# A change to a kernel

A Trainium2 kernel in raw Bass for eight cores. Each change is traced through the code before it is run; then its result is given, and at the end why.

## The inputs

From the reference program:

~~~python
kernel_name = 'mk_seq_postln_d1_jaxref_r8_8a362b'
~~~

The reference program's inputs, by name, type and shape, before any split over the cores:

~~~text
L0_attn_x: float32 [16, 512, 128]
L0_attn_Wq: float32 [128, 128]
L0_attn_bq: float32 [128]
L0_attn_Wk: float32 [128, 128]
L0_attn_bk: float32 [128]
L0_attn_Wv: float32 [128, 128]
L0_attn_bv: float32 [128]
L0_attn_Wo: float32 [128, 128]
L0_attn_bo: float32 [128]
L0_attn_Wks: float32 [128]
L0_attn_bks: float32 []
L0_ffn_gate_w: float32 [8, 128]
L0_ffn_w1: float32 [8, 128, 128]
L0_ffn_w2: float32 [8, 128, 128]
L0_ffn_w3: float32 [8, 128, 128]
L0_ffn_w1s: float32 [1, 128, 128]
L0_ffn_w2s: float32 [1, 128, 128]
L0_ffn_w3s: float32 [1, 128, 128]
~~~

## The kernel

This version passes the check below. Parts that the changes do not touch are left out, as marked.

~~~python
from contextlib import ExitStack
import numpy as np
import concourse.bass as bass
from concourse import mybir
ALU = mybir.AluOpType
ACT = mybir.ActivationFunctionType
F32 = mybir.dt.float32
BF16 = mybir.dt.bfloat16
F32R = mybir.dt.float32r
AX_X = mybir.AxisListType.X
CORES = 8
P = 128
BATCH, T, C = 16, 512, 128
SEQS = BATCH // CORES
HEADS = 16
HS = C // HEADS
KEEP = 64
QB = 64
NBLK = T // QB
NCAND = NBLK - 1
TURNS = SEQS * NBLK
EXPERTS = 8
NE = EXPERTS + 1
HIDDEN = 128
TILES = T // P
UNITS = 2
UT = SEQS * TILES // UNITS
UTOK = UT * P
SCALE = 1.0 / HS ** 0.5
EPS = 1e-5
MASKED = -1e30
KVS = 2 * C + 1
HALVES = 2
SLOTS = HEADS // HALVES
PAIRS = SLOTS // 2
GRP = 4
VW = C + 2 * HS
VRING = 3
KRING = 3
SHARED = EXPERTS
ORDER = [SHARED] + list(range(EXPERTS))
N_UP = UNITS * NE
BIG = -MASKED
CONST_PARTS = [("ident", P), ("before", P), ("seen", P), ("future", P), ("future0", P), ("minus_same", P),
# ... lines 45 to 64 left out
def post_ln_layer(nc, x, x_t, wq_t, bq, w_kvs, b_kvs, wo_t, bo, gate_t, w1, w3, w2, consts, out):
    gate_dram = nc.dram_tensor("gate_dram", (UNITS, EXPERTS, UTOK), F32, kind="Internal").ap()
    with ExitStack() as ctx:
        def sb(name, shape, dt=F32):
            return ctx.enter_context(nc.sbuf_tensor(name, shape, dt))
        def bank(name):
            return ctx.enter_context(nc.psum_tensor(name, [P, 512], F32))
        def sem(name):
            return ctx.enter_context(nc.semaphore(name))
# ... lines 74 to 97 left out
        wo2 = sb("wo2", [P, 2, C])
# ... lines 99 to 104 left out
        xn_sb = sb("xn_sb", [P, SEQS, TILES, C])
# ... lines 106 to 122 left out
        probs = sb("probs", [P, 2, HEADS, QB])
        rden = sb("rden", [P, 2, QB])
        attn = sb("attn", [P, SEQS, 2, 2, QB])
        z1 = sb("z1", [P, UNITS, UT, C])
        stats = sb("stats", [P, 2, UT, 6])
        mv = sb("mv", [P, 2, UT, 2])
        var = sb("var", [P, 2, UT])
        rstd = sb("rstd", [P, 2, UT])
        eps = sb("eps", [P, UT])
        warm = sb("warm", [P, UT])
        minus_half = sb("minus_half", [P, UT])
        x1 = sb("x1", [P, UNITS, UT, C])
# ... lines 135 to 146 left out
        gate_b = [sb("gate_b", [P, EXPERTS, UTOK]),
                  qbd_bf[:].rearrange("p s k j q -> p (s k j q)").bitcast(F32).rearrange("p (e t) -> p e t", e=EXPERTS)]
# ... lines 149 to 152 left out
        xe = sb("xe", [P, 2, UTOK])
        halves_of_x = q_hl[:].rearrange("p s k v q -> p s (k v q)").rearrange("p s (w t) -> p s w t", w=2)
        x_hi, x_lo = halves_of_x[:, :, 0, :], halves_of_x[:, :, 1, :]
        tanh_g = probs[:, 0].rearrange("p h q -> p (h q)").rearrange("p (b t) -> p b t", t=UTOK)
        hid = probs[:, 1].rearrange("p h q -> p (h q)").rearrange("p (b t) -> p b t", t=UTOK)
        z2 = z1
        y_sb = xn_sb[:].rearrange("p s t c -> p (s t) c").rearrange("p (u j) c -> p u j c", j=UT)
# ... lines 160 to 162 left out
        bank_o = bank("bank_o")
        bank_m = bank("bank_m")
# ... lines 165 to 167 left out
        xt_in = [sem(f"xt_in{s}") for s in range(SEQS)]
        xn_in = sem("xn_in")
        gate_out = sem("gate_out")
        gate_in = [sem("gate_in0"), sem("gate_in1")]
        y_out = sem("y_out")
        q_done, kv_done, tp_done, count_done = sem("q_done"), sem("kv_done"), sem("tp_done"), sem("count_done")
        a_done, b_done, o_done, y_done = sem("a_done"), sem("b_done"), sem("o_done"), sem("y_done")
# ... lines 175 to 179 left out
        bq_in, qbd_zeroed, wq_ready, wkvs_ready = sem("bq_in"), sem("qbd_zeroed"), sem("wq_ready"), sem("wkvs_ready")
        bias_ready, bias_new_zeroed, bias_new_ready = sem("bias_ready"), sem("bias_new_zeroed"), sem("bias_new_ready")
        x1t_ready, lexp_ready, gate_rows_ready = sem("x1t_ready"), sem("lexp_ready"), sem("gate_rows_ready")
        tanh_done, x_hi_ready, w_hi_ready = sem("tanh_done"), sem("x_hi_ready"), sem("w_hi_ready")
        wo2_ready = sem("wo2_ready")
        tables_ready, ones_zeroed = sem("tables_ready"), sem("ones_zeroed")
        qbf_ready, qhi_ready, q_lo_done = sem("qbf_ready"), sem("qhi_ready"), sem("q_lo_done")
        kvs_ready, ties_done, beats_ready = sem("kvs_ready"), sem("ties_done"), sem("beats_ready")
        perm_ready, mask_ready, max_ready = sem("perm_ready"), sem("mask_ready"), sem("max_ready")
        rden_done, attn_ready, z1_ready = sem("rden_done"), sem("attn_ready"), sem("z1_ready")
        stats_done, mv_ready, x1_ready = sem("stats_done"), sem("mv_ready"), sem("x1_ready")
        gate_step, lsub_ready, gate_ready = sem("gate_step"), sem("lsub_ready"), sem("gate_ready")
        gated_done, hid_ready, x_lo_ready = sem("gated_done"), sem("hid_ready"), [sem("x_lo_ready0"), sem("x_lo_ready1")]
        z2_ready, stats2_done, mv2_ready, y_ready = sem("z2_ready"), sem("stats2_done"), sem("mv2_ready"), sem("y_ready")
        half_set, vals_zeroed = sem("half_set"), sem("vals_zeroed")
        kt_lo_ready, kt_hi_ready, vals_ready = sem("kt_lo_ready"), sem("kt_hi_ready"), sem("vals_ready")
        weighted, res_ready, w_lo_ready = sem("weighted"), sem("res_ready"), sem("w_lo_ready")
        var_done, rstd_ready = sem("var_done"), sem("rstd_ready")
        var2_done, rstd2_ready, xe_ready = sem("var2_done"), sem("rstd2_ready"), sem("xe_ready")
        N_WQ, N_WEIGHTS = 2, 5
        GATES_FIRST = 2
        HALF_ROWS = [slice(P // HALVES * g, P // HALVES * (g + 1)) for g in range(HALVES)]
        FIRST = 2
        SPREAD = 16 * SLOTS
        ZEROING = 3
        W_PIECE = NE // 3
        W_PIECES = [(w, slice(e, e + W_PIECE)) for w in range(2) for e in range(0, NE, W_PIECE)]
        W_HI_AT, W_LO_AT = 7, 8
        BY_POOL = (6,)
        def wait(eng, s, count):
            if count > 0:
                eng.wait_ge(s, count)
        def turn_of(i):
            return i % SEQS, i // SEQS
        def cand_of(k):
            return max(k, 1)
        def nth(s, c):
            return SEQS * (c - 1) + s + 1
        def by_head_dim(ap):
            return ap.rearrange("p (g s d) -> p g d s", g=HALVES, s=SLOTS)
        def in_rows(ap):
            return ap.rearrange("p (g d s) -> p g d s", g=HALVES, s=SLOTS)
        def slot_rows(h):
            return slice(h, P, SLOTS)
        def nth_tile(s, t):
            return SEQS * t + s + 1
        def place(s, t):
            half = TILES // UNITS
            return t // half, half * s + t % half
        def mask_of(s, k):
            return mask0[:] if k == 0 else mask[:, s, k - 1, :]
        def banks_of(n):
            return bank_a if n % 2 == 0 else bank_b
        def x_of(n):
            return x1t[:, n // NE, :] if n % NE == 0 else xe[:, n % 2, :]
        block = ctx.enter_context(nc.Block())
        @block.sync
        def _(sp):
            sp.dma_start(xt_sb[:, 0, :], x_t[0]).then_inc(xt_in[0], 16)
            sp.dma_start(wkvs_in_sb[:], w_kvs).then_inc(wkvs_in, 16)
            sp.dma_start(table[:], consts).then_inc(table_in, 16)
            sp.dma_start(xt_sb[:, 1, :], x_t[1]).then_inc(xt_in[1], 16)
            for s in range(SEQS):
                sp.dma_start(xn_sb[:, s], x[s].rearrange("(t p) c -> p t c", p=P)).then_inc(xn_in, 16)
            sp.wait_ge(qbd_zeroed, ZEROING)
            for s in range(SEQS):
                sp.wait_ge(q_ready, s + 1)
                for h in range(SLOTS):
                    sp.dma_start(qbd_bf[slot_rows(h), s, FIRST:NBLK, h, :],
                                 q_bf[slot_rows(h), s, FIRST * QB:T].rearrange("p (k q) -> p k q", q=QB)
                                 ).then_inc(spread_bf_in[s], 16)
                sp.wait_ge(q_lo_done, s + 1)
                for h in range(SLOTS):
                    sp.dma_start(qbd_hl[slot_rows(h), s, FIRST:NBLK, :, h, :].rearrange("p k v q -> p (k v) q").bitcast(F32),
                                 q_hl[slot_rows(h), s, FIRST:NBLK].rearrange("p k v q -> p (k v) q").bitcast(F32)
                                 ).then_inc(spread_hl_in[s], 16)
            for dst, src in [(wo_in, wo_t), (gate_w[:], gate_t), (w_in[:, 0], w1), (w_in[:, 1], w3), (w2_sb[:], w2)]:
                sp.dma_start(dst, src).then_inc(weights_in, 16)
            for u in range(UNITS):
                sp.wait_ge(gate_rows_ready, u + 1)
                sp.dma_start(gate_dram[u], gate_rows[:]).then_inc(gate_out, 16)
                sp.wait_ge(gate_out, 16 * u + 16)
                if u == 0:
                    sp.wait_ge(w_lo_ready, len(W_PIECES))
                    sp.wait_ge(wo2_ready, 1)
                else:
                    sp.wait_ge(a_done, HALVES * TURNS)
                for part, e in enumerate((slice(0, GATES_FIRST), slice(GATES_FIRST, EXPERTS))):
                    sp.dma_start(gate_b[u][:, e, :].rearrange("p e t -> p (e t)"),
                                 gate_dram[u, e].rearrange("e t -> (e t)").partition_broadcast(P)
                                 ).then_inc(gate_in[part], 16)
            half = TILES // UNITS
            for u in range(UNITS):
                sp.wait_ge(y_ready, u + 1)
                for s in range(SEQS):
                    sp.dma_start(out[s].rearrange("(t p) c -> p t c", p=P)[:, half * u:half * (u + 1), :],
                                 y_sb[:, u, half * s:half * (s + 1), :]).then_inc(y_out, 16)
            sp.wait_ge(y_out, 16 * UNITS * SEQS)
        @block.gpsimd
        def _(pool):
# ... lines 280 to 287 left out
            def spread_lo(s):
                shape = [P, FIRST, SLOTS, QB]
                pool.tensor_tensor(
                    qbd_hl[:, s, 0:FIRST, 1], q_hl[:, s, 0:FIRST, 1].unsqueeze(2).to_broadcast(shape),
                    tables["head"].unsqueeze(1).unsqueeze(3).to_broadcast(shape), ALU.mult).then_inc(qlo_ready, 1)
            def chosen(s, c):
                pool.wait_ge(beats_ready, nth(s, c))
                wait(pool, kv_done, nth(s, c) - 1 if c > 1 else s)
                pool.tensor_scalar(perm[:], tables["slot"], wins[:], None, ALU.is_equal).then_inc(perm_ready, 1)
# ... lines 297 to 312 left out
            def weigh(i):
                pool.wait_ge(exp_done, HALVES * i + 2)
                e = probs[0:QB, i % 2]
                pool.tensor_tensor(e, e, tables["times"][0:QB, :].unsqueeze(1).to_broadcast([QB, HEADS, QB]),
                                   ALU.mult).then_inc(weighted, 1)
            def inverse_deviation(u, sets, moments_ready, added, ready):
                pool.wait_ge(moments_ready, u + 1)
                pool.tensor_tensor(var[:, sets], mv[:, sets, :, 1], eps[:], ALU.add).then_inc(added, 1)
                pool.wait_ge(added, u + 1)
                pool.tensor_tensor(rstd[:, sets], var[:, sets], minus_half[:], ALU.pow).then_inc(ready, 1)
            def scale_x(n):
                u, e = n // NE, n % NE
                if e == 0:
                    return
                if e in (1, 1 + GATES_FIRST):
                    pool.wait_ge(gate_in[0 if e == 1 else 1], 16 * u + 16)
                wait(pool, x_lo_ready[n % 2], n // 2)
                pool.tensor_tensor(x_of(n), x1t[:, u, :], gate_b[u][:, ORDER[e], :], ALU.mult).then_inc(xe_ready, 1)
            def lower_x(n):
                pool.wait_ge(x_hi_ready, n + 1)
                pool.tensor_tensor(x_lo[:, n % 2, :], x_of(n), x_hi[:, n % 2, :], ALU.subtract).then_inc(x_lo_ready[n % 2], 1)
            pool.wait_ge(table_in, 16)
            def begin(s):
                pool.wait_ge(q_lo_done, s + 1)
                spread_lo(s)
                spread_values(s, 1)
            begin(0)
            for i in range(TURNS + 2):
# ... lines 341 to 351 left out
                if i in (3, 4):
                    pool.wait_ge(bo_in, 16)
                    pool.wait_ge(xn_in, 16 * SEQS)
                    pool.tensor_tensor(xn_sb[:, i - 3], xn_sb[:, i - 3], bo_sb[:].unsqueeze(1).to_broadcast([P, TILES, C]),
                                       ALU.add).then_inc(res_ready, 1)
                if 0 <= i - W_LO_AT < len(W_PIECES):
                    w, of = W_PIECES[i - W_LO_AT]
                    pool.wait_ge(w_hi_ready, i - W_LO_AT + 1)
                    pool.tensor_tensor(w_lo[:, w, of, :], w_in[:, w, of, :], w_hi[:, w, of, :], ALU.subtract).then_inc(w_lo_ready, 1)
                if i == 11:
                    inverse_deviation(0, 0, mv_ready, var_done, rstd_ready)
            for n in range(N_UP):
                if n == 4:
                    inverse_deviation(1, 0, mv_ready, var_done, rstd_ready)
                if n == NE + 4:
                    inverse_deviation(0, 1, mv2_ready, var2_done, rstd2_ready)
                scale_x(n)
                if n - 1 in BY_POOL:
                    lower_x(n - 1)
            inverse_deviation(1, 1, mv2_ready, var2_done, rstd2_ready)
        @block.tensor
        def _(pe):
            def mm(out_, lhs, rhs, start=True, stop=True):
                return pe.matmul(out_, lhs, rhs, start=start, stop=stop, skip_group_check=True)
            m_read = [q_lo_done, 0]
            def use_bank_m(reader, count_after):
                wait(pe, *m_read)
                m_read[:] = reader, count_after
            def turn_bq():
                pe.wait_ge(bq_row_ready, 2)
                mm(bank_o[:, 0:1], bq_row[:], ones_row[:]).then_inc(bq_done, 1)
            def queries(s):
                pe.wait_ge(xt_in[s], 16)
                use_bank_m(q_lo_done, s + 1)
                mm(bank_m[:], wq_sb[:], xt_sb[:, s, :]).then_inc(q_done, 1)
            def project(s, c):
                if c == 1:
                    pe.wait_ge(xt_in[s], 16)
                    mm(bank_kv[s][:, 0:KVS], xt_sb[:, s, 0:P], wkvs_sb[:]).then_inc(kv_done, 1)
                    return
                pe.wait_ge(mask_ready, nth(s, c - 1))
                mm(bank_kv[s][KEEP:P, 0:KVS], xt_sb[:, s, QB * c:QB * (c + 1)], wkvs_sb[:])
                pe.wait_ge(perm_ready, nth(s, c - 1))
                mm(bank_kv[s][0:KEEP, 0:KVS], perm[:], kvs[:, s, (c - 1) % 2, :]).then_inc(kv_done, 1)
            def turn(s, c):
                pe.wait_ge(kvs_ready, nth(s, c))
                pe.transpose(bank_kv[s][:, 3 * P:4 * P], kvs[:, s, c % 2, 2 * C:KVS].to_broadcast([P, P]), ident)
                use_bank_m(kt_lo_ready, nth(s, c))
                pe.transpose(bank_m[:, 0:P], kvs[:, s, c % 2, 0:C], ident).then_inc(tp_done, 1)
            def count(s, c):
                pe.wait_ge(beats_ready, nth(s, c))
                mm(bank_kv[s][:, 3 * P:4 * P], seen_bf[:], beats[:], stop=False)
                mm(bank_kv[s][:, 3 * P:4 * P], ident_bf[:], future_bf[:], start=False).then_inc(count_done, 1)
# ... lines 405 to 450 left out
            def values(i):
                s, k = turn_of(i)
                c = cand_of(k)
                wait(pe, attn_ready, i)
                pe.wait_ge(vals_ready, nth(s, c))
                pe.wait_ge(exp_done, HALVES * i + 2)
                if k == 0:
                    pe.wait_ge(weighted, s + 1)
                for col in range(2):
                    for r in range(2):
                        for g in range(GRP):
                            rows = slice(32 * g, 32 * g + 32)
                            lhs = ones_pair[:, r, :] if col else vals[:, s, c % VRING, C * r + 32 * g:C * r + 32 * g + 32]
                            h = 4 * g + 2 * r
                            last = mm(bank_o[rows, P * col:P * (col + 1)], lhs,
                                      probs[:, i % 2, h:h + 2, :].rearrange("p h q -> p (h q)"),
                                      start=col == 0 and r == 0, stop=r == 1)
                last.then_inc(o_done, 1)
            def project_out(s, t):
                n = nth_tile(s, t)
                pe.wait_ge(attn_ready, SEQS * (2 * t + 1) + s + 1)
                if n == 1:
                    pe.wait_ge(wo2_ready, 1)
                use_bank_m(z1_ready, n)
                for h in range(2):
                    last = mm(bank_m[:, 0:C], attn[:, s, h].rearrange("p k q -> p (k q)"), wo2[:, h, :],
                              start=h == 0, stop=h == 1)
                last.then_inc(y_done, 1)
            def turn_x1(u):
                pe.wait_ge(x1_ready, u + 1)
                use_bank_m(x1t_ready, u + 1)
                for t in range(UT):
                    last = pe.transpose(bank_m[:, t * P:(t + 1) * P], x1[:, u, t, :], ident)
                last.then_inc(x1t_done, 1)
            def gate_logits(u):
                use_bank_m(lsub_ready, u + 1)
                for t in range(UT):
                    last = mm(bank_m[:, EXPERTS * t:EXPERTS * (t + 1)], x1t[:, u, t * P:(t + 1) * P], gate_w[:])
                last.then_inc(logit_done, 1)
            def turn_gates(u):
                pe.wait_ge(gate_ready, u + 1)
                use_bank_m(gate_rows_ready, u + 1)
                for t in range(UT):
                    last = pe.transpose(bank_m[0:EXPERTS, t * P:(t + 1) * P], gate[:, t, :], ident)
                last.then_inc(gatet_done, 1)
            def up(n):
                e = ORDER[n % NE]
                if n == 0:
                    pe.wait_ge(max_ready, HALVES * TURNS)
                    pe.wait_ge(w_lo_ready, len(W_PIECES))
                elif n == 1:
                    pe.wait_ge(exp_done, HALVES * TURNS)
                else:
                    pe.wait_ge(hid_ready, n - 1)
                pe.wait_ge(x_lo_ready[n % 2], n // 2 + 1)
                hi, lo = x_hi[:, n % 2, :], x_lo[:, n % 2, :]
                for w, (bank_, done) in enumerate(zip(banks_of(n), (g_done, u_done))):
                    mm(bank_[:], w_hi[:, w, e, :], hi, stop=False)
                    mm(bank_[:], w_hi[:, w, e, :], lo, start=False, stop=False)
                    mm(bank_[:], w_lo[:, w, e, :], hi, start=False).then_inc(done, 1)
            def down(n):
                u, e = n // NE, n % NE
                pe.wait_ge(hid_ready, n + 1)
                if e == 0:
                    pe.wait_ge(mask_ready, nth(SEQS - 1, NCAND))
                    pe.wait_ge(kt_lo_ready, nth(SEQS - 1, NCAND))
                for t in range(UT):
                    last = mm(bank_kv[u][:, t * C:(t + 1) * C], hid[:, n % 2, t * P:(t + 1) * P], w2_sb[:, ORDER[e], :],
                              start=e == 0 and t == 0, stop=e == NE - 1)
                if e == NE - 1:
                    last.then_inc(ffn_done, 1)
# ... lines 522 to 530 left out
            for i in range(TURNS + 2):
# ... lines 532 to 548 left out
                    turn(1, 1)
                if i < TURNS and k + 2 <= NCAND:
                    project(s, k + 2)
                if i >= TURNS:
                    up(i - TURNS)
                if i == 12:
                    turn_x1(0)
                if i == 13:
                    gate_logits(0)
                if i >= 2:
                    values(i - 2)
            project_out(0, TILES - 1)
            for n in range(N_UP):
                if 2 <= n + 1 < N_UP:
                    up(n + 1)
                if n == 0:
                    project_out(1, TILES - 1)
                down(n)
                if n == 2:
                    turn_x1(1)
                if n == 3:
                    gate_logits(1)
                if n == 5:
                    turn_gates(1)
        @block.scalar
        def _(act):
# ... lines 575 to 587 left out
            def queries(s):
                act.wait_ge(q_done, s + 1)
                act.activation(q_bf[:, s], bank_m[:], ACT.Identity, bias=bq_sb[:])
                act.activation(q_hl[:, s, :, 0, :], bank_m[:].rearrange("p (k q) -> p k q", q=QB), ACT.Identity,
                               bias=bq_sb[:]).then_inc(q_ready, 1)
            def keys(s, c):
                act.wait_ge(tp_done, nth(s, c))
                if c > KRING:
                    act.wait_ge(b_done, HALVES * (SEQS * (c - KRING) + s + 1))
                act.activation(kt_hi[:, s, c % KRING, :], bank_m[:, 0:P], ACT.Copy).then_inc(kt_hi_ready, 1)
                act.activation(kt_bf[:, s, c % KRING, :], bank_m[:, 0:P], ACT.Copy).then_inc(kt_ready, 1)
            def masks(s, c):
                act.wait_ge(count_done, nth(s, c))
                act.activation(mask[:, s, c - 1, :], bank_kv[s][:, 3 * P:4 * P], ACT.Relu, bias=too_many[:],
                               scale=BIG).then_inc(mask_ready, 1)
            def exps(i, g):
                act.wait_ge(b_done, HALVES * i + g + 1)
                act.activation(probs[:, i % 2, SLOTS * g:SLOTS * (g + 1)].rearrange("p h q -> p (h q)"),
                               bank_b[g][:], ACT.Exp, scale=SCALE).then_inc(exp_done, 1)
            def copy_x1t(u):
                act.wait_ge(x1t_done, u + 1)
                act.wait_ge(kv_done, nth(SEQS - 1, NCAND))
                act.activation(x1t[:, u], bank_m[:], ACT.Copy).then_inc(x1t_ready, 1)
            def exp_gates(u):
                act.wait_ge(lsub_ready, u + 1)
                act.activation(lexp[:], lsub[:], ACT.Exp).then_inc(lexp_ready, 1)
            def copy_gates(u):
                act.wait_ge(gatet_done, u + 1)
                wait(act, gate_out, 16 * u)
                act.activation(gate_rows[:], bank_m[0:EXPERTS, :], ACT.Copy).then_inc(gate_rows_ready, 1)
            def upper_x(n):
                if n < 2:
                    act.wait_ge(qhi_ready, SEQS)
                    act.wait_ge(qlo_ready, SEQS)
                    act.wait_ge(spread_hl_in[n], SPREAD)
                    act.wait_ge(b_done, HALVES * SEQS * FIRST)
                wait(act, u_done, n - 1)
                if n % NE:
                    act.wait_ge(xe_ready, n - n // NE)
                else:
                    act.wait_ge(x1t_ready, n // NE + 1)
                act.activation(x_hi[:, n % 2, :], x_of(n), ACT.Copy).then_inc(x_hi_ready, 1)
            def tanh(n):
                act.wait_ge(g_done, n + 1)
                if n < 2:
                    act.wait_ge(o_done, TURNS - 1)
                wait(act, hid_ready, n - 1)
                act.activation(tanh_g[:, n % 2], banks_of(n)[0][:], ACT.Tanh, scale=0.5).then_inc(tanh_done, 1)
            queries(0)
            keys(0, 1)
            queries(1)
            for i in range(TURNS + 1):
# ... lines 640 to 650 left out
                if i == 13:
                    exp_gates(0)
                if i == 12:
                    copy_x1t(0)
                if 0 <= i - W_HI_AT < len(W_PIECES):
                    w, of = W_PIECES[i - W_HI_AT]
                    act.wait_ge(weights_in, 16 * N_WEIGHTS)
                    act.activation(w_hi[:, w, of, :], w_in[:, w, of, :], ACT.Copy).then_inc(w_hi_ready, 1)
                if i == 13:
                    upper_x(0)
                if i == 15:
                    upper_x(1)
            for n in range(N_UP):
                if n < 2:
                    upper_x(n + 2)
                tanh(n)
                if 2 <= n < N_UP - 2:
                    upper_x(n + 2)
                if n == 3:
                    copy_x1t(1)
                if n == 4:
                    exp_gates(1)
                if n == 5:
                    copy_gates(1)
        @block.vector
        def _(dve):
# ... lines 677 to 695 left out
            def spread(from_, to, done):
                shape = [P, FIRST, SLOTS, QB]
                dve.tensor_tensor(to, from_.unsqueeze(2).to_broadcast(shape),
                                  tables["head"].unsqueeze(1).unsqueeze(3).to_broadcast(shape), ALU.mult).then_inc(done, 1)
            def spread_bf(s):
                spread(q_bf[:, s, 0:FIRST * QB].rearrange("p (k q) -> p k q", q=QB), qbd_bf[:, s, 0:FIRST], qbf_ready)
            def spread_hi(s):
                spread(q_hl[:, s, 0:FIRST, 0], qbd_hl[:, s, 0:FIRST, 0], qhi_ready)
            def split_q(s):
                dve.wait_ge(q_ready, s + 1)
                dve.scalar_tensor_tensor(q_hl[:, s, :, 1, :], bank_m[:].rearrange("p (k q) -> p k q", q=QB), bq_sb[:],
                                         q_hl[:, s, :, 0, :], ALU.add, ALU.subtract).then_inc(q_lo_done, 1)
            def split_keys(s, c):
                dve.wait_ge(kt_hi_ready, nth(s, c))
                dve.wait_ge(kt_ready, nth(s, c))
                dve.tensor_tensor(kt_lo[:, s, c % KRING, :], bank_m[:, 0:P], kt_hi[:, s, c % KRING, :],
                                  ALU.subtract).then_inc(kt_lo_ready, 1)
            def candidates(s, c):
                dve.wait_ge(kv_done, nth(s, c))
                if c > 2:
                    dve.wait_ge(vals_ready, nth(s, c - 2))
                bias = bias_all if c == 1 else bias_new
                if c == 2 and s == 0:
                    dve.wait_ge(bias_new_ready, 1)
                dve.tensor_tensor(kvs[:, s, c % 2, :], bank_kv[s][:, 0:KVS], bias[:], ALU.add).then_inc(kvs_ready, 1)
            def ranks(s, c):
                dve.wait_ge(tp_done, nth(s, c))
                own = kvs[:, s, c % 2, 2 * C:KVS]
                others = bank_kv[s][:, 3 * P:4 * P]
                dve.scalar_tensor_tensor(ties[:], others, own, tables["before"], ALU.is_equal, ALU.mult).then_inc(ties_done, 1)
                dve.wait_ge(ties_done, nth(s, c))
                wait(dve, count_done, nth(s, c) - 1)
                wait(dve, perm_ready, min(nth(s, c) - 1, SEQS * (NCAND - 1)))
                dve.scalar_tensor_tensor(beats[:], others, own, ties[:], ALU.is_lt, ALU.add,
                                         accum_out=wins[:]).then_inc(beats_ready, 1)
            def maxima(i):
                wait(dve, maxmask_ready, HALVES * (i - 1))
                for g in range(HALVES):
                    dve.wait_ge(a_done, HALVES * i + g + 1)
                    dve.tensor_reduce(rowmax[:, i % 2, g], bank_a[g][:].rearrange("p (a j) -> p a j", a=PAIRS),
                                      AX_X, ALU.max).then_inc(max_ready, 1)
            def normalise(i):
                s, k = turn_of(i)
                dve.wait_ge(o_done, i + 1)
                dve.reciprocal(rden[:].rearrange("p h q -> p (h q)"), bank_o[:, P:2 * P]).then_inc(rden_done, 1)
                dve.wait_ge(rden_done, i + 1)
                if k >= 2 and k % 2 == 0:
                    dve.wait_ge(y_done, nth_tile(s, k // 2 - 1))
                dve.tensor_tensor(attn[:, s, :, k % 2, :], bank_o[:, 0:P].rearrange("p (h q) -> p h q", h=2), rden[:],
                                  ALU.mult).then_inc(attn_ready, 1)
            def residual(s, t):
                u, j = place(s, t)
                n = nth_tile(s, t)
                dve.wait_ge(y_done, n)
                if t == 0:
                    dve.wait_ge(res_ready, s + 1)
                dve.tensor_tensor(z1[:, u, j, :], bank_m[:, 0:C], xn_sb[:, s, t, :], ALU.add).then_inc(z1_ready, 1)
            def moments(u, sets, z, summed, ready):
                for t in range(UT):
                    dve.bn_stats(stats[:, sets, t, :], z[:, t, :]).then_inc(summed, 1)
                dve.wait_ge(summed, UT * (u + 1))
                for t in range(UT):
                    last = dve.bn_aggr(mv[:, sets, t, :], stats[:, sets, t, :])
                last.then_inc(ready, 1)
            def norm1_moments(u):
                dve.wait_ge(z1_ready, UT * (u + 1))
                moments(u, 0, z1[:, u], stats_done, mv_ready)
            def norm1(u):
                dve.wait_ge(rstd_ready, u + 1)
                for t in range(UT):
                    last = dve.tensor_scalar(x1[:, u, t, :], z1[:, u, t, :], mv[:, 0, t, 0:1], rstd[:, 0, t:t + 1],
                                             ALU.subtract, ALU.mult)
                last.then_inc(x1_ready, 1)
            def norm2_moments(u):
                dve.wait_ge(ffn_done, u + 1)
                dve.tensor_tensor(z2[:, u], bank_kv[u][:].rearrange("p (t c) -> p t c", c=C), x1[:, u], ALU.add).then_inc(z2_ready, 1)
                dve.wait_ge(z2_ready, u + 1)
                moments(u, 1, z2[:, u], stats2_done, mv2_ready)
            def norm2(u):
                dve.wait_ge(rstd2_ready, u + 1)
                for t in range(UT):
                    last = dve.tensor_scalar(y_sb[:, u, t, :], z2[:, u, t, :], mv[:, 1, t, 0:1], rstd[:, 1, t:t + 1],
                                             ALU.subtract, ALU.mult)
                last.then_inc(y_ready, 1)
            over_e = [P, UT, EXPERTS]
            over_ee = [P, UT, EXPERTS, EXPERTS]
            GATE_STEPS = 9
            def gates_shift(u):
                logits = bank_m[:, 0:UT * EXPERTS].rearrange("p (t e) -> p t e", e=EXPERTS)
                dve.wait_ge(logit_done, u + 1)
                dve.tensor_reduce(lmax[:], logits, AX_X, ALU.max).then_inc(gate_step, 1)
                dve.wait_ge(gate_step, GATE_STEPS * u + 1)
                dve.tensor_tensor(lsub[:], logits, lmax[:].unsqueeze(2).to_broadcast(over_e),
                                  ALU.subtract).then_inc(lsub_ready, 1)
            def gate_chain(u, ins, at_):
                ins.then_inc(gate_step, 1)
                dve.wait_ge(gate_step, GATE_STEPS * u + at_)
            def pairs_of_scores():
                return score[:].unsqueeze(2).to_broadcast(over_ee), score[:].unsqueeze(3).to_broadcast(over_ee)
            def gates_softmax(u):
                dve.wait_ge(lexp_ready, u + 1)
                gate_chain(u, dve.tensor_reduce(lsum[:], lexp[:], AX_X, ALU.add), 2)
                gate_chain(u, dve.reciprocal(linv[:], lsum[:]), 3)
                gate_chain(u, dve.tensor_tensor(score[:], lexp[:], linv[:].unsqueeze(2).to_broadcast(over_e), ALU.mult), 4)
                other, own = pairs_of_scores()
                gate_chain(u, dve.tensor_tensor(equal[:], other, own, ALU.is_equal), 5)
                ee = equal[:].rearrange("p t e f -> p t (e f)")
                gate_chain(u, dve.tensor_tensor(ee, ee, tables["lower8"].unsqueeze(1).to_broadcast(
                    [P, UT, EXPERTS ** 2]), ALU.mult), 6)
            def gates_choose(u):
                other, own = pairs_of_scores()
                gate_chain(u, dve.tensor_tensor(better[:], other, own, ALU.is_gt), 7)
                gate_chain(u, dve.tensor_tensor(better[:], better[:], equal[:], ALU.add), 8)
                gate_chain(u, dve.tensor_reduce(rank8[:], better[:], AX_X, ALU.add), 9)
                dve.scalar_tensor_tensor(gate[:], rank8[:], 1.5, score[:], ALU.is_lt, ALU.mult).then_inc(gate_ready, 1)
            def lower_x(n):
                dve.wait_ge(x_hi_ready, n + 1)
                dve.tensor_tensor(x_lo[:, n % 2, :], x_of(n), x_hi[:, n % 2, :], ALU.subtract).then_inc(x_lo_ready[n % 2], 1)
            def hidden(n):
                dve.wait_ge(tanh_done, n + 1)
                gated = tanh_g[:, n % 2]
                bank_of_g, bank_of_u = banks_of(n)
                dve.scalar_tensor_tensor(gated, gated, 1.0, bank_of_g[:], ALU.add, ALU.mult).then_inc(gated_done, 1)
                dve.wait_ge(u_done, n + 1)
                dve.wait_ge(gated_done, n + 1)
                dve.scalar_tensor_tensor(hid[:, n % 2, :], gated, 0.5, bank_of_u[:], ALU.mult, ALU.mult).then_inc(hid_ready, 1)
            dve.wait_ge(bias_in, 32)
            dve.tensor_copy(in_rows(bias_all[:, 0:C]), by_head_dim(bias_k_in[:])).then_inc(bias_ready, 1)
            dve.wait_ge(bias_ready, 1)
# ... lines 825 to 832 left out
            for i in range(TURNS + 2):
                s, k = turn_of(i)
                if i < TURNS and k < NCAND:
                    ranks(s, k + 1)
                if 1 <= i and turn_of(i - 1)[1] + 2 <= NCAND:
                    split_keys(turn_of(i - 1)[0], turn_of(i - 1)[1] + 2)
                if i > TURNS:
                    lower_x(2)
                if i >= 3:
                    normalise(i - 3)
                if i < TURNS:
                    maxima(i)
                if i == 12:
                    norm1(0)
                if i == 13:
                    gates_shift(0)
                if i == 0:
# ... lines 850 to 854 left out
                    candidates(s, k + 2)
                if i >= 4 and turn_of(i - 4)[1] % 2 == 1:
                    residual(turn_of(i - 4)[0], turn_of(i - 4)[1] // 2)
                if i == 5:
                    dve.wait_ge(weights_in, 16 * N_WEIGHTS)
                    for h in range(2):
                        last = dve.tensor_scalar(wo2[:, h, :], wo_in, tables["odd"][:, h:h + 1], None, ALU.mult)
                    last.then_inc(wo2_ready, 1)
                if i == 11:
                    norm1_moments(0)
                if i == 13:
                    gates_softmax(0)
                    gates_choose(0)
                if i == 14:
                    lower_x(0)
                if i == 16:
                    lower_x(1)
            lower_x(3)
            normalise(TURNS - 1)
            residual(0, TILES - 1)
            for n in range(N_UP):
                hidden(n)
                if n == 0:
                    residual(1, TILES - 1)
                if 2 <= n < N_UP - 2 and n + 2 not in BY_POOL:
                    lower_x(n + 2)
                if n == 0:
                    norm1_moments(1)
                if n == 1:
                    norm1(1)
                if n == 3:
                    gates_shift(1)
                if n == 4:
# ... lines 888 to 895 left out
def kernel(**inputs):
# ... lines 897 to 920 left out
    args = [nc.dram_tensor(n, v.shape, mybir.dt.from_np(v.dtype), kind="ExternalInput").ap() for n, v in maps[0].items()]
    args.append(nc.dram_tensor("out_y", (SEQS, T, C), F32, kind="ExternalOutput").ap())
# ... lines 923 to 926 left out
~~~

## The check

Each version is built for the chip and then run in the instruction-level simulator with its race detector on. The run must end, and the outputs must be finite and agree with the reference within bounds. A version can fail by a data race, a semaphore race, a deadlock, NaN or inf, wrong values, a read of memory that it has not written, or a refusal by the build. The simulator fills memory that was never written with NaN and refuses most reads of bytes that still belong to an earlier tile.

## Change 1, to the kernel above

~~~diff
--- before.py
+++ after.py
@@ -128,6 +128,7 @@
         mv = sb("mv", [P, 2, UT, 2])
         var = sb("var", [P, 2, UT])
         rstd = sb("rstd", [P, 2, UT])
+        shift = sb("shift", [P, UT])
         eps = sb("eps", [P, UT])
         warm = sb("warm", [P, UT])
         minus_half = sb("minus_half", [P, UT])
@@ -153,7 +154,7 @@
         xe = sb("xe", [P, 2, UTOK])
         halves_of_x = q_hl[:].rearrange("p s k v q -> p s (k v q)").rearrange("p s (w t) -> p s w t", w=2)
         x_hi, x_lo = halves_of_x[:, :, 0, :], halves_of_x[:, :, 1, :]
-        tanh_g = probs[:, 0].rearrange("p h q -> p (h q)").rearrange("p (b t) -> p b t", t=UTOK)
+        silu_g = probs[:, 0].rearrange("p h q -> p (h q)").rearrange("p (b t) -> p b t", t=UTOK)
         hid = probs[:, 1].rearrange("p h q -> p (h q)").rearrange("p (b t) -> p b t", t=UTOK)
         z2 = z1
         y_sb = xn_sb[:].rearrange("p s t c -> p (s t) c").rearrange("p (u j) c -> p u j c", j=UT)
@@ -168,7 +169,7 @@
         xt_in = [sem(f"xt_in{s}") for s in range(SEQS)]
         xn_in = sem("xn_in")
         gate_out = sem("gate_out")
-        gate_in = [sem("gate_in0"), sem("gate_in1")]
+        gate_in = [sem(f"gate_in{e}") for e in range(EXPERTS)]
         y_out = sem("y_out")
         q_done, kv_done, tp_done, count_done = sem("q_done"), sem("kv_done"), sem("tp_done"), sem("count_done")
         a_done, b_done, o_done, y_done = sem("a_done"), sem("b_done"), sem("o_done"), sem("y_done")
@@ -180,16 +181,16 @@
         bq_in, qbd_zeroed, wq_ready, wkvs_ready = sem("bq_in"), sem("qbd_zeroed"), sem("wq_ready"), sem("wkvs_ready")
         bias_ready, bias_new_zeroed, bias_new_ready = sem("bias_ready"), sem("bias_new_zeroed"), sem("bias_new_ready")
         x1t_ready, lexp_ready, gate_rows_ready = sem("x1t_ready"), sem("lexp_ready"), sem("gate_rows_ready")
-        tanh_done, x_hi_ready, w_hi_ready = sem("tanh_done"), sem("x_hi_ready"), sem("w_hi_ready")
+        silu_done, x_hi_ready, w_hi_ready = sem("silu_done"), sem("x_hi_ready"), sem("w_hi_ready")
         wo2_ready = sem("wo2_ready")
         tables_ready, ones_zeroed = sem("tables_ready"), sem("ones_zeroed")
         qbf_ready, qhi_ready, q_lo_done = sem("qbf_ready"), sem("qhi_ready"), sem("q_lo_done")
         kvs_ready, ties_done, beats_ready = sem("kvs_ready"), sem("ties_done"), sem("beats_ready")
         perm_ready, mask_ready, max_ready = sem("perm_ready"), sem("mask_ready"), sem("max_ready")
         rden_done, attn_ready, z1_ready = sem("rden_done"), sem("attn_ready"), sem("z1_ready")
-        stats_done, mv_ready, x1_ready = sem("stats_done"), sem("mv_ready"), sem("x1_ready")
+        stats_done, mv_ready, x1_ready, shift_ready = sem("stats_done"), sem("mv_ready"), sem("x1_ready"), sem("shift_ready")
         gate_step, lsub_ready, gate_ready = sem("gate_step"), sem("lsub_ready"), sem("gate_ready")
-        gated_done, hid_ready, x_lo_ready = sem("gated_done"), sem("hid_ready"), [sem("x_lo_ready0"), sem("x_lo_ready1")]
+        hid_ready, x_lo_ready = sem("hid_ready"), [sem("x_lo_ready0"), sem("x_lo_ready1")]
         z2_ready, stats2_done, mv2_ready, y_ready = sem("z2_ready"), sem("stats2_done"), sem("mv2_ready"), sem("y_ready")
         half_set, vals_zeroed = sem("half_set"), sem("vals_zeroed")
         kt_lo_ready, kt_hi_ready, vals_ready = sem("kt_lo_ready"), sem("kt_hi_ready"), sem("vals_ready")
@@ -197,7 +198,6 @@
         var_done, rstd_ready = sem("var_done"), sem("rstd_ready")
         var2_done, rstd2_ready, xe_ready = sem("var2_done"), sem("rstd2_ready"), sem("xe_ready")
         N_WQ, N_WEIGHTS = 2, 5
-        GATES_FIRST = 2
         HALF_ROWS = [slice(P // HALVES * g, P // HALVES * (g + 1)) for g in range(HALVES)]
         FIRST = 2
         SPREAD = 16 * SLOTS
@@ -226,6 +226,8 @@
         def place(s, t):
             half = TILES // UNITS
             return t // half, half * s + t % half
+        def y_bank(s, t):
+            return bank_o if (s, t) == (SEQS - 1, TILES - 1) else bank_m
         def mask_of(s, k):
             return mask0[:] if k == 0 else mask[:, s, k - 1, :]
         def banks_of(n):
@@ -264,10 +266,8 @@
                     sp.wait_ge(wo2_ready, 1)
                 else:
                     sp.wait_ge(a_done, HALVES * TURNS)
-                for part, e in enumerate((slice(0, GATES_FIRST), slice(GATES_FIRST, EXPERTS))):
-                    sp.dma_start(gate_b[u][:, e, :].rearrange("p e t -> p (e t)"),
-                                 gate_dram[u, e].rearrange("e t -> (e t)").partition_broadcast(P)
-                                 ).then_inc(gate_in[part], 16)
+                for e in range(EXPERTS):
+                    sp.dma_start(gate_b[u][:, e, :], gate_dram[u, e].partition_broadcast(P)).then_inc(gate_in[e], 16)
             half = TILES // UNITS
             for u in range(UNITS):
                 sp.wait_ge(y_ready, u + 1)
@@ -315,8 +315,10 @@
                 e = probs[0:QB, i % 2]
                 pool.tensor_tensor(e, e, tables["times"][0:QB, :].unsqueeze(1).to_broadcast([QB, HEADS, QB]),
                                    ALU.mult).then_inc(weighted, 1)
-            def inverse_deviation(u, sets, moments_ready, added, ready):
-                pool.wait_ge(moments_ready, u + 1)
+            def inverse_deviation(u, sets, moments_ready, per_unit, added, ready):
+                pool.wait_ge(moments_ready, per_unit * (u + 1))
+                if sets == 0:
+                    wait(pool, x1_ready, u)
                 pool.tensor_tensor(var[:, sets], mv[:, sets, :, 1], eps[:], ALU.add).then_inc(added, 1)
                 pool.wait_ge(added, u + 1)
                 pool.tensor_tensor(rstd[:, sets], var[:, sets], minus_half[:], ALU.pow).then_inc(ready, 1)
@@ -324,8 +326,7 @@
                 u, e = n // NE, n % NE
                 if e == 0:
                     return
-                if e in (1, 1 + GATES_FIRST):
-                    pool.wait_ge(gate_in[0 if e == 1 else 1], 16 * u + 16)
+                pool.wait_ge(gate_in[ORDER[e]], 16 * u + 16)
                 wait(pool, x_lo_ready[n % 2], n // 2)
                 pool.tensor_tensor(x_of(n), x1t[:, u, :], gate_b[u][:, ORDER[e], :], ALU.mult).then_inc(xe_ready, 1)
             def lower_x(n):
@@ -359,16 +360,16 @@
                     pool.wait_ge(w_hi_ready, i - W_LO_AT + 1)
                     pool.tensor_tensor(w_lo[:, w, of, :], w_in[:, w, of, :], w_hi[:, w, of, :], ALU.subtract).then_inc(w_lo_ready, 1)
                 if i == 11:
-                    inverse_deviation(0, 0, mv_ready, var_done, rstd_ready)
+                    inverse_deviation(0, 0, mv_ready, UT, var_done, rstd_ready)
             for n in range(N_UP):
-                if n == 4:
-                    inverse_deviation(1, 0, mv_ready, var_done, rstd_ready)
+                if n == 3:
+                    inverse_deviation(1, 0, mv_ready, UT, var_done, rstd_ready)
                 if n == NE + 4:
-                    inverse_deviation(0, 1, mv2_ready, var2_done, rstd2_ready)
+                    inverse_deviation(0, 1, mv2_ready, 1, var2_done, rstd2_ready)
                 scale_x(n)
                 if n - 1 in BY_POOL:
                     lower_x(n - 1)
-            inverse_deviation(1, 1, mv2_ready, var2_done, rstd2_ready)
+            inverse_deviation(1, 1, mv2_ready, 1, var2_done, rstd2_ready)
         @block.tensor
         def _(pe):
             def mm(out_, lhs, rhs, start=True, stop=True):
@@ -471,9 +472,10 @@
                 pe.wait_ge(attn_ready, SEQS * (2 * t + 1) + s + 1)
                 if n == 1:
                     pe.wait_ge(wo2_ready, 1)
-                use_bank_m(z1_ready, n)
+                if n < SEQS * TILES:
+                    use_bank_m(z1_ready, n)
                 for h in range(2):
-                    last = mm(bank_m[:, 0:C], attn[:, s, h].rearrange("p k q -> p (k q)"), wo2[:, h, :],
+                    last = mm(y_bank(s, t)[:, 0:C], attn[:, s, h].rearrange("p k q -> p (k q)"), wo2[:, h, :],
                               start=h == 0, stop=h == 1)
                 last.then_inc(y_done, 1)
             def turn_x1(u):
@@ -549,8 +551,8 @@
                     turn(1, 1)
                 if i < TURNS and k + 2 <= NCAND:
                     project(s, k + 2)
-                if i >= TURNS:
-                    up(i - TURNS)
+                if i == TURNS:
+                    up(0)
                 if i == 12:
                     turn_x1(0)
                 if i == 13:
@@ -558,17 +560,17 @@
                 if i >= 2:
                     values(i - 2)
             project_out(0, TILES - 1)
+            up(1)
+            project_out(1, TILES - 1)
             for n in range(N_UP):
                 if 2 <= n + 1 < N_UP:
                     up(n + 1)
-                if n == 0:
-                    project_out(1, TILES - 1)
                 down(n)
+                if n == 1:
+                    turn_x1(1)
                 if n == 2:
-                    turn_x1(1)
-                if n == 3:
                     gate_logits(1)
-                if n == 5:
+                if n == 4:
                     turn_gates(1)
         @block.scalar
         def _(act):
@@ -604,6 +606,13 @@
                 act.wait_ge(b_done, HALVES * i + g + 1)
                 act.activation(probs[:, i % 2, SLOTS * g:SLOTS * (g + 1)].rearrange("p h q -> p (h q)"),
                                bank_b[g][:], ACT.Exp, scale=SCALE).then_inc(exp_done, 1)
+            def norm1(u):
+                act.wait_ge(shift_ready, u + 1)
+                act.wait_ge(rstd_ready, u + 1)
+                for t in range(UT):
+                    last = act.activation(x1[:, u, t, :], z1[:, u, t, :], ACT.Identity, bias=shift[:, t:t + 1],
+                                          scale=rstd[:, 0, t:t + 1])
+                last.then_inc(x1_ready, 1)
             def copy_x1t(u):
                 act.wait_ge(x1t_done, u + 1)
                 act.wait_ge(kv_done, nth(SEQS - 1, NCAND))
@@ -627,12 +636,12 @@
                 else:
                     act.wait_ge(x1t_ready, n // NE + 1)
                 act.activation(x_hi[:, n % 2, :], x_of(n), ACT.Copy).then_inc(x_hi_ready, 1)
-            def tanh(n):
+            def silu(n):
                 act.wait_ge(g_done, n + 1)
                 if n < 2:
                     act.wait_ge(o_done, TURNS - 1)
                 wait(act, hid_ready, n - 1)
-                act.activation(tanh_g[:, n % 2], banks_of(n)[0][:], ACT.Tanh, scale=0.5).then_inc(tanh_done, 1)
+                act.activation(silu_g[:, n % 2], banks_of(n)[0][:], ACT.Silu).then_inc(silu_done, 1)
             queries(0)
             keys(0, 1)
             queries(1)
@@ -651,6 +660,7 @@
                 if i == 13:
                     exp_gates(0)
                 if i == 12:
+                    norm1(0)
                     copy_x1t(0)
                 if 0 <= i - W_HI_AT < len(W_PIECES):
                     w, of = W_PIECES[i - W_HI_AT]
@@ -663,12 +673,14 @@
             for n in range(N_UP):
                 if n < 2:
                     upper_x(n + 2)
-                tanh(n)
+                silu(n)
                 if 2 <= n < N_UP - 2:
                     upper_x(n + 2)
+                if n == 1:
+                    norm1(1)
+                if n == 2:
+                    copy_x1t(1)
                 if n == 3:
-                    copy_x1t(1)
-                if n == 4:
                     exp_gates(1)
                 if n == 5:
                     copy_gates(1)
@@ -749,28 +761,30 @@
                 dve.wait_ge(y_done, n)
                 if t == 0:
                     dve.wait_ge(res_ready, s + 1)
-                dve.tensor_tensor(z1[:, u, j, :], bank_m[:, 0:C], xn_sb[:, s, t, :], ALU.add).then_inc(z1_ready, 1)
-            def moments(u, sets, z, summed, ready):
-                for t in range(UT):
-                    dve.bn_stats(stats[:, sets, t, :], z[:, t, :]).then_inc(summed, 1)
-                dve.wait_ge(summed, UT * (u + 1))
-                for t in range(UT):
-                    last = dve.bn_aggr(mv[:, sets, t, :], stats[:, sets, t, :])
-                last.then_inc(ready, 1)
-            def norm1_moments(u):
-                dve.wait_ge(z1_ready, UT * (u + 1))
-                moments(u, 0, z1[:, u], stats_done, mv_ready)
-            def norm1(u):
+                dve.tensor_tensor(z1[:, u, j, :], y_bank(s, t)[:, 0:C], xn_sb[:, s, t, :], ALU.add).then_inc(z1_ready, 1)
+            def tile_moments(s, t):
+                u, j = place(s, t)
+                n = nth_tile(s, t)
+                dve.wait_ge(z1_ready, n)
+                if s == 0 and t == TILES // UNITS:
+                    dve.wait_ge(shift_ready, 1)
+                dve.bn_stats(stats[:, 0, j, :], z1[:, u, j, :]).then_inc(stats_done, 1)
+                dve.wait_ge(stats_done, n)
+                dve.bn_aggr(mv[:, 0, j, :], stats[:, 0, j, :]).then_inc(mv_ready, 1)
+            def shift1(u):
                 dve.wait_ge(rstd_ready, u + 1)
-                for t in range(UT):
-                    last = dve.tensor_scalar(x1[:, u, t, :], z1[:, u, t, :], mv[:, 0, t, 0:1], rstd[:, 0, t:t + 1],
-                                             ALU.subtract, ALU.mult)
-                last.then_inc(x1_ready, 1)
+                wait(dve, x1_ready, u)
+                dve.scalar_tensor_tensor(shift[:], mv[:, 0, :, 0], -1.0, rstd[:, 0], ALU.mult, ALU.mult).then_inc(shift_ready, 1)
             def norm2_moments(u):
                 dve.wait_ge(ffn_done, u + 1)
                 dve.tensor_tensor(z2[:, u], bank_kv[u][:].rearrange("p (t c) -> p t c", c=C), x1[:, u], ALU.add).then_inc(z2_ready, 1)
                 dve.wait_ge(z2_ready, u + 1)
-                moments(u, 1, z2[:, u], stats2_done, mv2_ready)
+                for t in range(UT):
+                    dve.bn_stats(stats[:, 1, t, :], z2[:, u, t, :]).then_inc(stats2_done, 1)
+                dve.wait_ge(stats2_done, UT * (u + 1))
+                for t in range(UT):
+                    last = dve.bn_aggr(mv[:, 1, t, :], stats[:, 1, t, :])
+                last.then_inc(mv2_ready, 1)
             def norm2(u):
                 dve.wait_ge(rstd2_ready, u + 1)
                 for t in range(UT):
@@ -812,13 +826,9 @@
                 dve.wait_ge(x_hi_ready, n + 1)
                 dve.tensor_tensor(x_lo[:, n % 2, :], x_of(n), x_hi[:, n % 2, :], ALU.subtract).then_inc(x_lo_ready[n % 2], 1)
             def hidden(n):
-                dve.wait_ge(tanh_done, n + 1)
-                gated = tanh_g[:, n % 2]
-                bank_of_g, bank_of_u = banks_of(n)
-                dve.scalar_tensor_tensor(gated, gated, 1.0, bank_of_g[:], ALU.add, ALU.mult).then_inc(gated_done, 1)
+                dve.wait_ge(silu_done, n + 1)
                 dve.wait_ge(u_done, n + 1)
-                dve.wait_ge(gated_done, n + 1)
-                dve.scalar_tensor_tensor(hid[:, n % 2, :], gated, 0.5, bank_of_u[:], ALU.mult, ALU.mult).then_inc(hid_ready, 1)
+                dve.tensor_tensor(hid[:, n % 2, :], silu_g[:, n % 2], banks_of(n)[1][:], ALU.mult).then_inc(hid_ready, 1)
             dve.wait_ge(bias_in, 32)
             dve.tensor_copy(in_rows(bias_all[:, 0:C]), by_head_dim(bias_k_in[:])).then_inc(bias_ready, 1)
             dve.wait_ge(bias_ready, 1)
@@ -836,14 +846,14 @@
                     ranks(s, k + 1)
                 if 1 <= i and turn_of(i - 1)[1] + 2 <= NCAND:
                     split_keys(turn_of(i - 1)[0], turn_of(i - 1)[1] + 2)
+                if i >= 3:
+                    normalise(i - 3)
                 if i > TURNS:
                     lower_x(2)
-                if i >= 3:
-                    normalise(i - 3)
                 if i < TURNS:
                     maxima(i)
                 if i == 12:
-                    norm1(0)
+                    shift1(0)
                 if i == 13:
                     gates_shift(0)
                 if i == 0:
@@ -855,13 +865,12 @@
                     candidates(s, k + 2)
                 if i >= 4 and turn_of(i - 4)[1] % 2 == 1:
                     residual(turn_of(i - 4)[0], turn_of(i - 4)[1] // 2)
+                    tile_moments(turn_of(i - 4)[0], turn_of(i - 4)[1] // 2)
                 if i == 5:
                     dve.wait_ge(weights_in, 16 * N_WEIGHTS)
                     for h in range(2):
                         last = dve.tensor_scalar(wo2[:, h, :], wo_in, tables["odd"][:, h:h + 1], None, ALU.mult)
                     last.then_inc(wo2_ready, 1)
-                if i == 11:
-                    norm1_moments(0)
                 if i == 13:
                     gates_softmax(0)
                     gates_choose(0)
@@ -869,19 +878,18 @@
                     lower_x(0)
                 if i == 16:
                     lower_x(1)
-            lower_x(3)
             normalise(TURNS - 1)
             residual(0, TILES - 1)
+            residual(1, TILES - 1)
+            tile_moments(0, TILES - 1)
+            tile_moments(1, TILES - 1)
+            lower_x(3)
             for n in range(N_UP):
+                if n == 1:
+                    shift1(1)
                 hidden(n)
-                if n == 0:
-                    residual(1, TILES - 1)
                 if 2 <= n < N_UP - 2 and n + 2 not in BY_POOL:
                     lower_x(n + 2)
-                if n == 0:
-                    norm1_moments(1)
-                if n == 1:
-                    norm1(1)
                 if n == 3:
                     gates_shift(1)
                 if n == 4:
~~~

### Trace

1. The diff, in order.
- New SBUF `shift` [P, UT], 16 bytes per partition.
- `tanh_g` becomes `silu_g`, still on `probs[:, 0]`.
- `gate_in` goes from two semaphores to eight. `shift_ready` is added, `tanh_done` renamed, `gated_done` dropped.
- `y_bank` sends tile (1, 3) to `bank_o`.
- SP issues one gate DMA per expert on `gate_in[e]`.
- Pool: `inverse_deviation` gains `per_unit` and an `x1_ready` wait, and unit 1 moves to n == 3. `scale_x` waits on `gate_in[ORDER[e]]` at every expert.
- PE: `up(1)` and `project_out(1, 3)` move; `turn_x1(1)`, `gate_logits(1)`, `turn_gates(1)` come one trip earlier.
- ACT: new `norm1`, `Silu` for `Tanh`, earlier `copy_x1t(1)` and `exp_gates(1)`.
- DVE: moments per tile, `shift1`, a one-instruction `hidden`, reordered `lower_x(2)`, `lower_x(3)`, residuals.

2. Names and operands. `shift` is written by `shift1` before ACT `norm1` reads it behind `shift_ready`. Bias and scale are both [P, 1] pointers, which ACTIVATE takes. `hidden` multiplies SBUF `silu_g` by one PSUM bank: one PSUM input, legal. Six more semaphores net; the total cannot be formed. Silu is a listed function.

3. Per-tile moments. Residuals run at i = 6, 7, 10, 11, 14, 15 and then after the loop, so `mv_ready` reaches 4 at i = 11 with tiles (0,0), (1,0), (0,1), (1,1), which `place` maps to u = 0. Pool waits for 4, then 8. Does tile (0, 2) overwrite `mv[:, 0, 0]` too early? `dve.wait_ge(shift_ready, 1)` precedes it, and `shift1(0)` itself waited on `rstd_ready` 1, so Pool has read `mv`. The RAW from `bn_stats` to `bn_aggr` has `stats_done` n, equal to the running count.

4. Single buffers. `shift1(1)` waits for `x1_ready` 1; Pool's second write of `rstd[:, 0]` waits for the same, which follows ACT's last read and, through `shift_ready`, DVE's. z2 aliases z1, but `norm2_moments` waits `ffn_done`, which lies behind `turn_x1` and so behind `x1_ready`. Closed.

5. `bank_o` for the last projection. `project_out(1, 3)` waits `attn_ready` 2*7 + 1 + 1 = 16, so `normalise(15)` has finished with `bank_o`. `residual(1, 3)` reads it behind `y_done` 8. `m_read` stays at (`z1_ready`, 7), the last real reader of `bank_m`, when `turn_x1(1)` uses it.

6. Deadlock around the tail. PE: `up(0)` at i = 16, `project_out(0, 3)`, `up(1)`, `project_out(1, 3)`. `up(1)` needs `lower_x(1)`, done by DVE at i = 16. DVE then runs `lower_x(2)` after `normalise(14)`; it needs `upper_x(2)`, which needs `u_done` 1 and `xe_ready` 2. Pool's n == 3 block needs `mv_ready` 8, given before `lower_x(3)`; then `scale_x(3)` feeds `upper_x(3)`, then `lower_x(3)`, `hidden(0)`. `shift1(1)` needs `rstd_ready` 2, already given. ACT `norm1(1)` follows `silu(1)`; PE `turn_x1(1)` follows `down(1)`. No cycle here.

7. Later trips. `copy_x1t(1)` at ACT n = 2 needs `turn_x1(1)`; `gate_logits(1)` follows `down(2)`; DVE `gates_shift(1)` at n = 3. `turn_gates(1)` comes after `down(4)` and needs `gate_ready` 2, whose call is in the omitted DVE lines. `copy_gates(1)` is at ACT n = 5, before `upper_x(8)`, so the gate cannot depend on `lower_x(8)` without already having hung in the passing code.

8. Buffers whose waits were removed. The `gated_done` RAW went with its instruction. `silu(n)` waits `hid_ready` n - 1 before reusing a slot. `hid[n % 2]` was read by `down(n - 2)`; PE issues `up(n)` after that, matmuls complete in order, and `hidden(n)` waits for `silu_done` and `u_done`. Bank reuse by `up(n + 2)` waits `hid_ready` n + 1, past both the ACT and DVE reads.

9. `gate_in`. Each of the eight semaphores now gets two DMAs: 16 for u = 0 and 16 for u = 1. Is the u = 1 increment always after Pool's `>= 16` wait of u = 0? In the passing code the last u = 0 wait came at e = 3, well before the second gates existed. Now it is made at each expert, the last at n = 8: `ORDER[8]` = 7, waiting `gate_in[7] >= 16`.

10. What SP needs before it issues the u = 1 DMAs: `gate_rows_ready` 2, `gate_out` 32, `a_done` 32. `gate_rows_ready` 2 comes from ACT `copy_gates(1)` at n == 5. Just before it, at n = 5, ACT did `upper_x(7)`, which waits `xe_ready` 7 - 0 = 7. Seven increments mean `scale_x(1)` to `scale_x(7)`, so waits on `gate_in[0]` to `gate_in[6]` have passed. Those seven are ordered.

11. Is `scale_x(8)` ordered as well? Its `xe_ready` 8 is first waited by `upper_x(8)`, at ACT n = 6, after `copy_gates(1)`. PE's path to `turn_gates(1)` needs `hid_ready` 5 and x_lo of 5 at most. DVE `lower_x(8)` at n = 6 also sits behind `upper_x(8)`. Pool may still be at n = 7 (`lower_x(6)`). So nothing makes Pool's u = 0 wait on `gate_in[7]` precede SP's u = 1 DMA on the same semaphore.

12. Could SP's own queue supply the order? Both DMAs are issued from SP, but SP never waits on `gate_in` between them. The Trainium skill's DMA page says completion is not FIFO per issuing engine, and that two in-flight DMAs sharing one semaphore can let a wait pass before the first has landed: one semaphore per in-flight slot. Waiting `gate_out` 32 covers only the DRAM writes. The passing code keeps this discipline elsewhere: `xt_in[s]`, `spread_bf_in[s]` are separate, and shared ones such as `weights_in` are awaited at their total.

13. Consequence: `gate_in[7] >= 16` for u = 0 can be met by increments of the u = 1 DMA, and the read of `gate_b[0][:, 7]` would then be unordered with its own DMA. In simulated time the first DMA is long finished, so values would be right; a detector that judges by order, not time, would object. The u = 1 waits of 32 are totals and sound.

14. Weighing. Deadlock, buffer reuse and operands close on the printed lines. The one open place is the ninth use of the per-expert semaphores: eight covers seven. It is a shared-semaphore ambiguity, so a semaphore race is forecast; the remaining doubt is whether the detector credits one queue's DMAs with in-order completion.

Verdict before the run: it fails with a semaphore race (chance of passing: 30 in 100).

### Result

The version failed with a semaphore race.

~~~text
SemaphoreRace: SP (I-124) increments semaphore 121:gate_in7 from 16 to 32 and is not ordered after Pool (I-378)'s wait for it >= 16, which can be met by SP (I-112) (incremented it to 16) and also by this update: on hardware the wait may pass after either.
~~~

## Trying a fix

Step 11 found it: SP (I-124), the u = 1 load raising gate_in7 from 16 to 32, is unordered against Pool (I-378), `scale_x(8)`'s wait for 16, meant for SP (I-112). SP must learn that this wait has passed; the eighth `xe_ready` tells it for all eight semaphores.

~~~diff
--- before.py
+++ after.py
@@ -267,4 +267,5 @@
                 else:
                     sp.wait_ge(a_done, HALVES * TURNS)
+                    sp.wait_ge(xe_ready, EXPERTS)
                 for e in range(EXPERTS):
                     sp.dma_start(gate_b[u][:, e, :], gate_dram[u, e].partition_broadcast(P)).then_inc(gate_in[e], 16)
~~~

The eighth `xe_ready` comes from `scale_x(8)`, after every u = 0 wait on `gate_in`, so all u = 1 increments follow them. Pool reaches n = 8 with `lower_x(6)` and unit-0 gates only, so no cycle with SP forms; the first unit-1 gate wait is at n = 10. No semaphore or buffer is added. The remaining doubt is a second race in the moved tail that the first stop hid, or Silu's values. Chance of passing: 85 in 100.

The patched version passed the check.

The run confirms that ordering SP's unit 1 loads after the eighth `xe_ready` closes the race, and that nothing it hid fails; the patched version was not run on a chip. "SP must learn that this wait has passed" is false: SP could instead have waited for the unit 0 count itself. "With `lower_x(6)` and unit-0 gates only" is false too: on its way to n = 8 Pool also passes `inverse_deviation(1, 0, ...)` at n == 3 and the `x_lo_ready` waits of `scale_x`. None of those needs a unit 1 gate, so the conclusion that no cycle forms stands. The patch adds more order than needed: seven loads already ordered now also wait for `scale_x(8)`, giving up that overlap.

## Why change 1 failed

The deciding rule comes from how a wait for at least a count works. An increment that the wait did not count is safe when ordered after the wait, or after the increments that the wait counted. Issue order on SP's queue gives neither, since SP did not wait for the first load.

Before the change, the last unit 0 wait stood at e = 3, under `if e in (1, 1 + GATES_FIRST)`, so it preceded the third `xe_ready`, well inside the seven that `upper_x(7)` awaits before `copy_gates(1)`.

A chip is exposed too: the Trainium skill's DMA page says that two DMAs in flight on one semaphore can meet a wait before the first has landed. Actual harm was not run, and the late unit 1 issue makes it improbable.

The trace in hindsight. Steps 9 to 11 decided it, and they hold.

Step 14 is false in "the ninth use of the per-expert semaphores": unit 0 makes eight such waits, at n = 1 to 8, and the blamed one is the eighth.

The result settles the doubt in steps 12 and 14 for this case: the increments of these two DMAs on SP's queue, which share `gate_in7`, are not credited with landing in order. Step 7 rested partly on left-out DVE lines: of the unit 1 gate functions, `gates_shift(1)` alone is called on a printed line, so step 14's "close on the printed lines" claims too much. The patched version's pass supports that reading of the deadlocks and buffers but does not print those calls. Step 13's claim that the first DMA is finished in simulated time agrees with the message; that the failing version's values would be right was not shown.

To carry over. When one semaphore per item is reused across units, trace for every item, the last included, which count the next unit's issuer has observed that proves the earlier unit's wait passed, or its load landed. Here a consumer's count covered seven of the eight waits.
